# Overlapping the end of the attention output projection with the start of the expert slot pipeline (sync, scalar, tensor and vector streams)

A Trainium2 kernel in raw Bass, reviewed for correctness before it was run.

## The reference

~~~python
import numpy as np
import jax
import jax.numpy as jnp
def _softmax(x, axis=-1):
    return jax.nn.softmax(x, axis=axis)
def _gelu(x):
    return jax.nn.gelu(x, approximate=True)
def _silu(x):
    return jax.nn.silu(x)
def _sigmoid(x):
    return jax.nn.sigmoid(x)
def _layernorm(x, axis=-1, eps=1e-05):
    m = jnp.mean(x, axis=axis, keepdims=True)
    v = jnp.var(x, axis=axis, keepdims=True)
    return (x - m) / jnp.sqrt(v + eps)
def _scatter_add(tgt, idx, src, axis=0):
    return tgt.at[idx].add(src)
def _segment_sum(src, seg, n):
    return jax.ops.segment_sum(src, seg, n)
kernel_name = 'mk_seq_preln_d1_jaxref_r4_7b5705'
def setup_inputs(seed: int=0):
    np.random.seed(seed)
    _w = jnp.asarray
    def _L0_attn_setup():
        import jax, jax.numpy as jnp
        import numpy as np
        D_MODEL = 512
        N_HEADS = 32
        N_KV_HEADS = 8
        D_K = D_MODEL // N_HEADS
        REPS = N_HEADS // N_KV_HEADS
        B, S = (2, 512)
        key = jax.random.key(seed)
        ks = jax.random.split(key, 6)
        sd = 1.0 / np.sqrt(D_MODEL)
        return {'x': jax.random.normal(ks[0], (B, S, D_MODEL), jnp.float32), 'Wq': jax.random.normal(ks[1], (D_MODEL, N_HEADS * D_K), jnp.float32) * sd, 'bq': jnp.zeros((N_HEADS * D_K,), jnp.float32), 'Wk': jax.random.normal(ks[2], (D_MODEL, N_KV_HEADS * D_K), jnp.float32) * sd, 'bk': jnp.zeros((N_KV_HEADS * D_K,), jnp.float32), 'Wv': jax.random.normal(ks[3], (D_MODEL, N_KV_HEADS * D_K), jnp.float32) * sd, 'bv': jnp.zeros((N_KV_HEADS * D_K,), jnp.float32), 'Wo': jax.random.normal(ks[4], (N_HEADS * D_K, D_MODEL), jnp.float32) * sd, 'bo': jnp.zeros((D_MODEL,), jnp.float32)}
    _L0_attn_in = _L0_attn_setup()
    def _L0_ffn_setup():
        import jax, jax.numpy as jnp
        import numpy as np
        NUM_EXPERTS_PER_TOK = 2
        key = jax.random.key(seed)
        k1, k2, k3, k4 = jax.random.split(key, 4)
        B, S, D, O, E = (4, 512, 512, 512, 8)
        x = jax.random.normal(k1, (B, S, D), dtype=jnp.float32)
        gate_w = jax.random.normal(k2, (E, D), dtype=jnp.float32) * (1.0 / np.sqrt(D))
        expert_w = jax.random.normal(k3, (E, O, D), dtype=jnp.float32) * (1.0 / np.sqrt(D))
        expert_b = jax.random.normal(k4, (E, O), dtype=jnp.float32) * 0.01
        return {'x': x, 'gate_w': gate_w, 'expert_w': expert_w, 'expert_b': expert_b}
    _L0_ffn_in = _L0_ffn_setup()
    _d = {'L0_attn_x': _L0_attn_in['x'], 'L0_attn_Wq': _L0_attn_in['Wq'], 'L0_attn_bq': _L0_attn_in['bq'], 'L0_attn_Wk': _L0_attn_in['Wk'], 'L0_attn_bk': _L0_attn_in['bk'], 'L0_attn_Wv': _L0_attn_in['Wv'], 'L0_attn_bv': _L0_attn_in['bv'], 'L0_attn_Wo': _L0_attn_in['Wo'], 'L0_attn_bo': _L0_attn_in['bo'], 'L0_ffn_gate_w': _L0_ffn_in['gate_w'], 'L0_ffn_expert_w': _L0_ffn_in['expert_w'], 'L0_ffn_expert_b': _L0_ffn_in['expert_b']}
    _x0 = _d['L0_attn_x']
    _d['L0_attn_x'] = jax.random.normal(jax.random.fold_in(jax.random.key(seed), 1), (1, 2048, 512), dtype=_x0.dtype)
    del _x0
    return _d
def reference(L0_attn_x, L0_attn_Wq, L0_attn_bq, L0_attn_Wk, L0_attn_bk, L0_attn_Wv, L0_attn_bv, L0_attn_Wo, L0_attn_bo, L0_ffn_gate_w, L0_ffn_expert_w, L0_ffn_expert_b):
    def _L0_attn_ref(x, Wq, bq, Wk, bk, Wv, bv, Wo, bo):
        import jax, jax.numpy as jnp
        import numpy as np
        D_MODEL = 512
        N_HEADS = 32
        N_KV_HEADS = 8
        D_K = D_MODEL // N_HEADS
        REPS = N_HEADS // N_KV_HEADS
        B, S = (2, 512)
        b, s, _ = x.shape
        Q = (x @ Wq + bq).reshape(b, s, N_HEADS, D_K).transpose(0, 2, 1, 3)
        K = (x @ Wk + bk).reshape(b, s, N_KV_HEADS, D_K).transpose(0, 2, 1, 3)
        V = (x @ Wv + bv).reshape(b, s, N_KV_HEADS, D_K).transpose(0, 2, 1, 3)
        K = jnp.repeat(K, REPS, axis=1)
        V = jnp.repeat(V, REPS, axis=1)
        scores = jnp.einsum('bhqd,bhkd->bhqk', Q, K) / jnp.sqrt(jnp.float32(D_K))
        attn = jax.nn.softmax(scores, axis=-1)
        out = jnp.einsum('bhqk,bhkd->bhqd', attn, V)
        out = out.transpose(0, 2, 1, 3).reshape(b, s, N_HEADS * D_K)
        return out @ Wo + bo
    def _L0_ffn_ref(x, gate_w, expert_w, expert_b):
        import jax, jax.numpy as jnp
        import numpy as np
        NUM_EXPERTS_PER_TOK = 2
        B, S, D = x.shape
        xf = x.reshape(B * S, D)
        gate_logits = xf @ gate_w.T
        top_vals, top_idx = jax.lax.top_k(gate_logits, NUM_EXPERTS_PER_TOK)
        w = jax.nn.softmax(top_vals.astype(jnp.float32), axis=-1).astype(x.dtype)
        y_all = jnp.einsum('td,eod->teo', xf, expert_w) + expert_b[None, :, :]
        y_sel = jnp.take_along_axis(y_all, top_idx[:, :, None], axis=1)
        out = jnp.sum(y_sel * w[:, :, None], axis=1)
        return out.reshape(B, S, -1)
    x = L0_attn_x
    x = x + _L0_attn_ref(_layernorm(x, axis=-1), L0_attn_Wq, L0_attn_bq, L0_attn_Wk, L0_attn_bk, L0_attn_Wv, L0_attn_bv, L0_attn_Wo, L0_attn_bo)
    x = x + _L0_ffn_ref(_layernorm(x, axis=-1), L0_ffn_gate_w, L0_ffn_expert_w, L0_ffn_expert_b)
    return x
_drawn_inputs = setup_inputs
def setup_inputs(seed=0):
    import zlib
    import numpy as np
    out = dict(_drawn_inputs(seed))
    spreads = {'L0_attn_bq': (0.0, 0.312),
     'L0_attn_bk': (0.0, 0.8),
     'L0_attn_bv': (0.0, 0.1),
     'L0_attn_bo': (0.0, 0.1)}
    factors = {'L0_ffn_expert_b': 8.0}
    for name, (base, spread) in spreads.items():
        noise = np.random.default_rng([zlib.crc32(name.encode()), seed]).standard_normal(out[name].shape)
        drawn = base * np.exp(spread * noise) if base else spread * noise
        out[name] = jnp.asarray(drawn.astype(out[name].dtype))
    for name, factor in factors.items():
        out[name] = (out[name] * factor).astype(out[name].dtype)
    return out
~~~

## The kernel before

This version passed the check below.

Parts that the change does not touch are left out, as marked.

~~~python
from contextlib import ExitStack
import concourse.bass as bass
from concourse import mybir
ALU = mybir.AluOpType
ACT = mybir.ActivationFunctionType
AX = mybir.AxisListType
F32 = mybir.dt.float32
BF16 = mybir.dt.bfloat16
U32 = mybir.dt.uint32
F32R = mybir.dt.float32r
P = 128
EPS = 1e-5
def preln_attention_moe(nc, x, Wq, bq, Wk, bk, Wv, bv, Wo, bo, gate_w, expert_w, expert_b, out):
    _, T, D = x.shape
    E = gate_w.shape[1]
    KVD = Wk.shape[1]
    DK = 16
    G = KVD // DK
    REP = D // KVD
    KD = D // P
    CH = 512
    NC = T // CH
    TT = CH // P
    NKT = T // P
    NKC = T // CH
    N = G * NC
    SCALE = DK ** -0.5
    CROW = 3 * DK
    ROWS = CROW + 2
    HALVES = (0, 64)
    NQD = NKD = 3 * len(HALVES)
    PROJ = [(0, 0)] + [(0, u) for u in range(1, 5)] + [(c, 0) for c in range(1, NC)]
    EARLY = len(PROJ)
    PROJ += [(c, u) for c in range(1, NC) for u in (1, 2, 4, 3)]
    LAST = len(PROJ) - 1
    PROJ_BANK = [u if p < EARLY else [0, 1, 6, 7][u - 1] for p, (c, u) in enumerate(PROJ)]
    SLOTS = 4
    KSLOTS = 4
    BEHIND = 2
    SPLIT, TURN = 9, 11
    PRING = 16
    UNITS = NKT * REP
    SBANKS = [0, 1, 7]
    RING = [("score", u) for u in range(UNITS)]
    MUNITS = REP * TT * NKC // 2
    AHEAD = MUNITS - 2 * SPLIT
    def maximum_of(i, kt):
        return (i + 1, AHEAD + 2 * kt) if kt < SPLIT else (i + 2, 2 * (kt - SPLIT))
    NS = 2 * T // P + E - 1
    SR = 4
    PADS = E - 1
    NX = E * NKT + PADS
    FILL = 5
    TOK, FIRST, DIFF, RSTD, NMR, W = D, D + 1, D + 2, D + 4, D + 5, D + 6
    NO_TOKEN = 4.0 * T - 1.0
    EARLY_C = 2
    S1 = 2 * EARLY_C * TT - E + 1
    COUNTED = tuple(range(EARLY_C - 1, NC))
    GROUPS = NC - EARLY_C + 1
    S2 = S1 + (NS - S1) // 2
    TRING = 8
    S_EARLY = 2 * EARLY_C * TT + E - 1
    S_NEXT = 2 * (NC - 1) * TT + E - 1
    assert (NS - S1) % 2 == 0
    GV = KVD + E
    BLO = 64
    BROWS = BLO + E
    slots_x = nc.dram_tensor("slots_x", [NX * P, W], F32).ap()
    y_rows = nc.dram_tensor("y_rows", [2 * T, D], F32).ap()
    we_his = nc.dram_tensor("we_his", [E, KD, P, D], F32).ap()
    q_parts = nc.dram_tensor("q_parts", [2, D, T], F32).ap()
    k_parts = nc.dram_tensor("k_parts", [2, KVD, T], F32).ap()
    at_parts = nc.dram_tensor("at_parts", [2, D, T], F32).ap()
    sums_rec = nc.dram_tensor("sums_rec", [REP, CH], F32).ap()
# ... lines 75 to 77 left out
    with ExitStack() as ctx:
        def sb(name, shape, dt=F32):
            return ctx.enter_context(nc.sbuf_tensor(name, shape, dt))
        def in_turn(*turns):
            made = []
            for turn in turns:
                with ExitStack() as stack:
                    made.append([stack.enter_context(nc.sbuf_tensor(name, shape, dt)) for name, shape, dt in turn])
            return made
        def sem(name):
            return ctx.enter_context(nc.semaphore(name))
        bank = ctx.enter_context(nc.psum_tensor("bank", [P, 8, CH], F32))
# ... lines 90 to 105 left out
        steps128 = sb("steps128", [P, 1, NKT])
        slot_no = sb("slot_no", [P, NS - S1, 1])
        pair_no = sb("pair_no", [P, 1, GROUPS * E])
        tok_no = sb("tok_no", [P, NKT])
# ... lines 110 to 119 left out
        SH = 2 * REP * TT
# ... lines 121 to 140 left out
        row_i = sb("row_i", [P, NS], U32)
        gate_d = sb("gate_d", [P, SR, 1])
        gate_s = sb("gate_s", [P, 3, SR, 1])
        gate = sb("gate", [P, SR, 1])
        tok_f = sb("tok_f", [P, SR, 1])
        tok_i = sb("tok_i", [P, TRING, 1], U32)
        (o_hl,), = in_turn([("o_hl", [P, 2, CH], F32R)])
# ... lines 148 to 150 left out
        pair_grid = scratch[:, 128:128 + GROUPS * E * E].rearrange("p (a e j) -> p a e j", a=GROUPS, e=E)
        pair_done = scratch[:, 0:(S2 - S1) * GROUPS * E].rearrange("p (s e) -> p s e", e=GROUPS * E)
        be_raw = rec_b[:, :]
        (negated, parts_q, shift, _, wowc), (lists,) = in_turn(
# ... lines 155 to 159 left out
        grid8 = lists[:, 128:128 + E * E].rearrange("p (e j) -> p e j", e=E)
        done_before = lists[:, 256:256 + S1 * E].rearrange("p (s e) -> p s e", e=E)
        (xT, parts, qf), = in_turn(
            [("xT", [P, NC, KD, CH], F32), ("parts", [P, 5, 2, CH], F32R), ("qf", [P, 5, CH], F32)])
        with nc.sbuf_tensor("we_raw", [P, E, KD, D], F32) as we_raw:
            pass
        we_lo = sb("we_lo", [P, E, KD, D], F32R)
        (wo_raw, wo_hi), (wo_lo,) = in_turn(
            [("wo_raw", [P, KD, D], F32), ("wo_hi", [P, KD, D], F32R)],
            [("wo_lo", [P, KD, D], F32R)])
        xs = sb("xs", [P, SR, W])
        ys = sb("ys", [P, SR, D])
        (_, x_all), (_, q_st, arena_p, k_st, v_all) = in_turn(
            [("x_gap", [P, NKT * (W - D)], F32),
# ... lines 174 to 180 left out
        EA = 3
# ... lines 182 to 189 left out
        AT_PLACE = (0, 1, 2, 1)
# ... lines 191 to 197 left out
        FIN = 3
        N_EARLY, N_NEXT = EARLY_C * TT, (NC - 1) * TT
# ... lines 200 to 251 left out
        shift_dma = sem("shift_dma")
        o_ready = sem("o_ready")
        rec_ready = sem("rec_ready")
        o_dma = sem("o_dma")
# ... lines 256 to 270 left out
        elo_ready = sem("elo_ready")
        wo_full = sem("wo_full")
        x2_ready = sem("x2_ready")
        stats_ready = sem("stats_ready")
# ... lines 275 to 303 left out
        slots_ready = sem("slots_ready")
        list_ready = sem("list_ready")
        fill_dma = sem("fill_dma")
        sc_dma = [sem(f"sc_dma{c}") for c in range(NC)]
        be_zero = sem("be_zero")
        be_dma = sem("be_dma")
        be_ready = sem("be_ready")
        xs_dma = [sem(f"xs_dma{b}") for b in range(SR)]
        xsn_ready = sem("xsn_ready")
        bias_chosen = sem("bias_chosen")
# ... lines 314 to 319 left out
        step_t = sem("step_t")
        y_dma = [sem(f"y_dma{b}") for b in range(SR)]
        fin_dma = [sem(f"fin_dma{b}") for b in range(len(fin))]
        step_f = sem("step_f")
# ... lines 324 to 329 left out
        WO_BANKS, LG_BANK, RK_BANK, XT_BANK = (2, 3, 0, 1), 4, 5, 6
        TURN_WO, WO_GATES = (11, 12), (14, 15)
        LOGITS_AT, BACK_AT, RANKS_AT = {3: 2, 12: 3}, {4: 2, 13: 3}, {7: 2, 15: 3}
        GATES = {3: ("logits", 0), 5: ("back", 0), 7: ("logits", 1), 9: ("ranks", 0), 11: ("back", 1), 14: ("ranks", 1)}
        HEAD, UNROLL = S1 + 1, TRING
        LAPS = (NS - HEAD) // UNROLL
        REST = HEAD + LAPS * UNROLL
        def number(s):
            return s if isinstance(s, int) else HEAD + s[0] * UNROLL + s[1]
        def lap(s):
            return s // SR if isinstance(s, int) else s[0] * (UNROLL // SR) + (HEAD + s[1]) // SR
        def later(s, d):
            return s + d if isinstance(s, int) else (s[0], s[1] + d)
        def ring(s, size=SR):
            return (s if isinstance(s, int) else HEAD + s[1]) % size
        def first_pass(s):
            return isinstance(s, int) and s < SR
        def landed(b, slots):
            return 16 * len(range(b, slots, SR))
        def fin_count(n):
            return 32 * fin_place[:n + 1].count(fin_place[n])
# ... lines 351 to 355 left out
        def _(pool):
# ... lines 357 to 370 left out
            pool.iota(steps128[:, :, :], [[0, 1], [P, NKT]], base=0, channel_multiplier=0,
                      allow_small_or_imprecise_dtypes=True).then_inc(pool_step, 1)
            pool.iota(slot_no[:, :, :], [[1, NS - S1], [0, 1]], base=0, channel_multiplier=0,
                      allow_small_or_imprecise_dtypes=True).then_inc(pool_step, 1)
            pool.iota(region[:, :, :], [[0, TT], [T, E]], base=0, channel_multiplier=0,
# ... lines 376 to 437 left out
            def divide_outputs(i):
                g, qc = (i - 1) // NC, (i - 1) % NC
                pool.wait_ge(o_ready, i + 1)
                for h in range(REP):
                    row = 32 * h + DK
# ... lines 443 to 515 left out
            def place_outputs(s):
                pool.wait_ge(meta_read, s + 1)
                pool.wait_ge(y_evac, SR + s + 1)
                pool.indirect_dma_start(y_rows, bass.IndirectOffsetOnAxis(ap=tok_i[:, s % TRING, :], axis=0),
                                        ys[:, s % SR, :], None, bounds_check=2 * T - 1,
                                        oob_is_err=False).then_inc(y_dma[s % SR], 16)
            for n in range(TT, (NC - 1) * TT):
                scatter(n)
# ... lines 524 to 529 left out
        def _(sp):
# ... lines 531 to 576 left out
            def load_attention(c):
# ... lines 578 to 581 left out
                elif c == 3:
                    sp.wait_ge(wo_full, TT * 2)
                for a in range(2):
                    sp.dma_start(at_hl[c][a][:, :, :].bitcast(F32),
# ... lines 586 to 602 left out
            for i in range(N):
# ... lines 604 to 608 left out
                if i + SLOTS < N:
# ... lines 610 to 613 left out
                    load_queries(i + SLOTS)
            def load_hi(e):
                sp.dma_start(we_hi[:, e, :, :].bitcast(F32), we_his[e].rearrange("k p d -> p k d")).then_inc(hi_dma, 16)
            def load_slots(s):
                b = ring(s)
                if not first_pass(s):
                    wait_first(xt_full, number(s) - SR + 1)
                    wait_first(meta_read, number(s) - SR + 1)
                row = sp.value_load(row_i[0:1, bass.ds(number(s), 1)], min_val=0, max_val=(NX - 1) * P)
                sp.dma_start(xs[:, b, :], slots_x[bass.ds(row, P), :]).then_inc(xs_dma[b], 16)
            def bring_back(n):
                sp.wait_ge(fin_done, fin_before(n))
                for a in range(2):
                    sp.dma_start(fin[fin_place[n]][a], y_t[a][:, n, :]).then_inc(fin_dma[fin_place[n]], 16)
            def store_tile(n):
                sp.wait_ge(fin_done, n + 1)
                sp.dma_start(out_t[:, n, :], x2_all[:, n, 0:D]).then_inc(out_dma, 16)
            assert E == 8 and EA == 3
            load_attention(0)
            load_attention(1)
            sp.wait_ge(eh_dma, 16 * E * KD)
            sp.wait_ge(pv_done, PRING // REP + NKT * N)
            load_attention(2)
            sp.wait_ge(sums_dma, 16 * REP * N)
            load_hi(0)
            sp.wait_ge(recb_dma, 16 * REP * N)
            for e in (1, 2):
                load_hi(e)
            sp.wait_ge(wo_full, TT)
            load_hi(5)
            load_attention(3)
            load_hi(6)
            sp.wait_ge(be_zero, 1)
            for r in (0, BLO):
                sp.dma_start(be_raw[r:r + E, :], expert_b).then_inc(be_dma, 16)
            sp.wait_ge(wo_full, TT * 3)
            for e in (3, 4):
                load_hi(e)
            sp.wait_ge(wo_full, NKT)
            load_hi(7)
            for c in range(EARLY_C):
                sp.wait_ge(sc_dma[c], 32 * TT)
            sp.wait_ge(list_ready, 1)
            for s in range(S1):
                load_slots(s)
            for c in range(EARLY_C, NC):
                sp.wait_ge(sc_dma[c], 32 * TT)
            sp.wait_ge(list_ready, 2)
            FIRST_BACK = S_EARLY + 4
            for s in range(S1, NS):
                if s == S2:
                    sp.wait_ge(list_ready, 3)
                load_slots(s)
                n = s - FIRST_BACK
                if n in (0, N_EARLY):
                    for b in range(SR):
                        sp.wait_ge(y_dma[b], landed(b, S_EARLY if n == 0 else S_NEXT))
                if n >= 0:
                    bring_back(n)
                if n >= 3:
                    store_tile(n - 3)
            assert NS - FIRST_BACK == N_NEXT
            for n in range(N_NEXT - 3, N_NEXT):
                store_tile(n)
            for b in range(SR):
                sp.wait_ge(y_dma[b], landed(b, NS))
            sp.wait_ge(xt_full, NS)
            sp.wait_ge(meta_read, NS)
            for n in range(N_NEXT, NKT):
                bring_back(n)
            for n in range(N_NEXT, NKT):
                store_tile(n)
            sp.wait_ge(out_dma, 16 * NKT)
        @block.scalar
        def _(act):
            for s, n in ((t_evac, 2), (p_ready, 3)):
                act.sem_inc(s, n)
            act.wait_ge(consts, 1)
            act.activation(table_warm[:, 0:1], eps_sb[:, :], ACT.Sqrt)
            act.wait_ge(x_ready, 2)
# ... lines 694 to 726 left out
                evacuate_projection(4 + c)
            for p in range(EARLY, LAST):
                if PROJ[p][1] == 1:
                    act.wait_ge(parts_stored, 16 * p)
                evacuate_projection(p)
                if p == EARLY + 3:
                    act.wait_ge(wo_dma, 16)
                    act.activation(wo_hi[:, :, :], wo_raw[:, :, :], ACT.Copy).then_inc(wo_split, 1)
                    act.activation(table_warm[:, 1:2], eps_sb[:, :], ACT.Exp)
            def copy_outputs(i):
                act.wait_ge(pv_done, PRING // REP + NKT * i)
                act.wait_ge(o_lo, 1 + i)
                act.activation(o_acc[:, :], bank[:, 6, :], ACT.Copy).then_inc(o_ready, 1)
            def round_(i):
                first = isinstance(i, int) and i == 0
                for u in range(UNITS):
                    if first and u == REP + 2:
                        evacuate_projection(LAST)
                    if not first and u == REP * (BEHIND - 1) + 3:
                        copy_outputs(i)
                    act.wait_ge(s_full, UNITS * i + u + 1)
                    if u % REP == 0:
                        act.wait_ge(pv_done, NKT * i + u // REP + 1)
                    act.activation(probs[:, u % PRING, :], bank[:, ring_bank(i, ("score", u)), :],
                                   ACT.Exp, scale=SCALE).then_inc(p_ready, 1)
            for i in range(N):
                round_(i)
            copy_outputs(N)
            def hi(dst, src):
                return act.activation(dst, src, ACT.Copy)
            def logits_evac(k):
                act.wait_ge(lg_full, k + 1)
                act.activation(lgT, bank[:, LG_BANK, :], ACT.Copy).then_inc(lgT_ready, 1)
            def deviation2(n):
                act.wait_ge(var_ready, n + 1)
                act.activation(std2[:, n:n + 1], mv2[:, n, 1:2], ACT.Sqrt, bias=eps_sb[:, 0:1]).then_inc(std2_ready, 1)
            for n in range(NKT):
                if n in LOGITS_AT:
                    logits_evac(LOGITS_AT[n])
                deviation2(n)
            def transposed_hi(s):
                q, b = number(s), ring(s, 2)
                act.wait_ge(xt_full, q + 1)
                hi(x2T_hi[:, b, :, :], bank[:, XT_BANK + b, :].rearrange("p (k s) -> p k s", k=KD)).then_inc(xt_hi, 1)
            def normalise_slots(s):
                b = ring(s)
                act.wait_ge(xs_dma[b], lap(s) * 16 + 16)
                act.activation(xs[:, b, 0:D], xs[:, b, 0:D], ACT.Identity, bias=xs[:, b, NMR:NMR + 1],
                               scale=xs[:, b, RSTD:RSTD + 1]).then_inc(xsn_ready, 1)
            def difference_exp(s):
                b = ring(s)
                act.activation(gate_d[:, b, :], xs[:, b, DIFF:DIFF + 1], ACT.Exp, scale=xs[:, b, RSTD:RSTD + 1]).then_inc(diff_exp, 1)
            def output_evac(s):
                n, b = number(s), ring(s)
                act.wait_ge(y_full, n + 1)
                act.wait_ge(gate_ready, n + 1)
                if not first_pass(s):
                    act.wait_ge(y_dma[b], lap(s) * 16)
                act.activation(ys[:, b, :], bank[:, b, :], ACT.Identity, scale=gate[:, b, :]).then_inc(y_evac, 1)
            def slot_step(s):
                last = isinstance(s, int) and s >= NS - 2
                if not last and s != S1 - 2:
                    normalise_slots(later(s, 2))
                if s != NS - 1:
                    transposed_hi(later(s, 1))
                    difference_exp(later(s, 1))
                output_evac(s)
                if s == S1 - 2:
                    normalise_slots(S1)
            normalise_slots(0)
            normalise_slots(1)
            transposed_hi(0)
            difference_exp(0)
            for s in range(HEAD):
                slot_step(s)
            with act.Fori(0, LAPS) as m:
                for j in range(UNROLL):
                    slot_step((m, j))
            for s in range(REST, NS):
                slot_step(s)
        @block.tensor
        def _(pe):
            pe.wait_ge(ident_ready, 1)
            pe.wait_ge(consts, 6)
            def transpose_chunk(c):
                for t in range(TT):
                    pe.wait_ge(xn_ready, c * TT + t + 1)
                    pe.wait_ge(t_evac, c * TT + t + 1)
                    for k in range(KD):
                        mm = pe.transpose(bank[:, 6 + t % 2, k * P:(k + 1) * P], xn[:, t, k * P:(k + 1) * P], ident[:, :])
                    mm.then_inc(t_full, 1)
            def projection_step(p, k):
                c, u = PROJ[p]
                before_p = [q for q in range(p) if PROJ_BANK[q] == PROJ_BANK[p]]
                if k == 0 and before_p:
                    pe.wait_ge(proj_evac, before_p[-1] + 1)
                w = wk_sb[:, k, :] if u == 0 else wq_sb[:, k, (u - 1) * P:u * P]
                mm = pe.matmul(bank[:, PROJ_BANK[p], :], w, xT[:, c, k, :], start=(k == 0), stop=(k == KD - 1))
                if k == KD - 1:
                    mm.then_inc(proj_full, 1)
            for c in range(NC):
                transpose_chunk(c)
                if c == 0:
                    pe.wait_ge(wk_dma, 16)
                if c == 0:
                    pe.wait_ge(wg_dma, 16)
                    pe.wait_ge(pool_step, 4)
# ... lines 834 to 897 left out
            ALONE = 2
# ... lines 899 to 980 left out
            def attention_step(i, kt):
# ... lines 982 to 989 left out
                def values(part):
                    if kt >= BEHIND:
                        if kt == BEHIND and part == 0:
                            pe.wait_ge(v_ready, i // NC + 1)
                            pe.wait_ge(proj_evac, len(PROJ))
                            pe.wait_ge(o_ready, i + 1)
                        value_product(i, kt - BEHIND, part)
                    elif i > 0:
# ... lines 998 to 1038 left out
            def attention_tile(n):
                c, q = n // TT, slice(n % TT * P, (n % TT + 1) * P)
                pe.wait_ge(at_dma[AT_PLACE[c]], at_count(c))
                if n >= len(WO_BANKS):
                    pe.wait_ge(x2_ready, n - len(WO_BANKS) + 1)
                product(bank[:, WO_BANKS[n % len(WO_BANKS)], :],
                        [lambda k: at_hl[c][0][:, k, q], lambda k: at_hl[c][1][:, k, q]],
                        [lambda k: wo_hi[:, k, :], lambda k: wo_lo[:, k, :]]).then_inc(wo_full, 1)
            for n in range(NKT):
                if n in LOGITS_AT:
                    gate_logits(LOGITS_AT[n])
                attention_tile(n)
                if n in BACK_AT:
                    logits_back(BACK_AT[n])
                if n in RANKS_AT:
                    ranks(RANKS_AT[n])
            def transpose_slots(s):
                q, b, b2 = number(s), ring(s), ring(s, 2)
                pe.wait_ge(xsn_ready, q + 1)
                pe.wait_ge(xt_evac, q + 1)
                for k in range(KD):
                    mm = pe.transpose(bank[:, XT_BANK + b2, k * P:(k + 1) * P], xs[:, b, k * P:(k + 1) * P], ident[:, :])
                mm.then_inc(xt_full, 1)
            def slot_step(s):
                n, b, b2 = number(s), ring(s), ring(s, 2)
                if s == S1:
                    pe.wait_ge(list_ready, 2)
                expert = pe.value_load(expert_i[0:1, bass.ds(n, 1)], min_val=0, max_val=E - 1)
                if s != NS - 1:
                    transpose_slots(later(s, 1))
                pe.wait_ge(xt_evac, 2 + n + 1)
                pe.wait_ge(y_evac, n + 1)
                pe.wait_ge(bias_chosen, n + 1)
                pe.matmul(bank[:, b, :], bias_row[:, b2:b2 + 1].to_broadcast([P, P]), be_hl, start=True, stop=False)
                product(bank[:, b, :], [lambda k: x2T_hi[:, b2, k, :], lambda k: x2T_lo[:, b2, k, :]],
                        [lambda k: we_hi[:, bass.ds(expert, 1), k, :].squeeze(1),
                         lambda k: we_lo[:, bass.ds(expert, 1), k, :].squeeze(1)], first=False).then_inc(y_full, 1)
            pe.wait_ge(x2_ready, NKT)
            pe.wait_ge(o_ready, N + 1)
            pe.wait_ge(elo_ready, E * KD)
            pe.wait_ge(hi_dma, 16 * E)
            pe.wait_ge(be_ready, 1)
            pe.wait_ge(list_ready, 1)
            transpose_slots(0)
            for s in range(HEAD):
                slot_step(s)
            with pe.Fori(0, LAPS) as m:
                for j in range(UNROLL):
                    slot_step((m, j))
            for s in range(REST, NS):
                slot_step(s)
        @block.vector
        def _(dve):
            for s, n in ((pv_done, PRING // REP), (m_done, 2),
                         (shift_dma, 1), (o_lo, 2), (o_ready, 1),
                         (xt_evac, 2), (y_evac, SR)):
                dve.sem_inc(s, n)
            dve.memset(eps_sb[:, :], EPS).then_inc(consts, 1)
            dve.memset(v_cur[:, :, DK:2 * DK], 1.0).then_inc(consts, 1)
            dve.memset(pad_row[:, :], 0.0).then_inc(consts, 1)
            dve.memset(wg_sb[:, :, :], 0.0).then_inc(consts, 1)
            dve.wait_ge(consts, 4)
            dve.memset(pad_row[:, TOK:TOK + 1], NO_TOKEN).then_inc(consts, 1)
            dve.wait_ge(ident_ready, 1)
            dve.reduce_sum(quarters[:, :], ident[:, :].rearrange("p (k e) -> p e k", e=32), AX.X).then_inc(consts, 1)
            def chain(s, base):
                n = [0]
                def link(ins):
                    n[0] += 1
                    ins.then_inc(s, 1)
                    dve.wait_ge(s, base + n[0])
                    dve.sem_inc(dve_passed, 1)
                return link
            STEPS_N = TT * 2 + 1
            def normalise_chunk(c):
                link = chain(step_n, STEPS_N * c)
                for t in range(TT):
                    dve.wait_ge(x_ready, t + 1 if c == 0 else TT + c)
                    link(dve.bn_stats(stats[:, t, :], x_all[:, bass.ds(c * TT + t, 1), :].squeeze(1)))
                for t in range(TT):
# ... lines 1119 to 1204 left out
            def choose_second(k):
# ... lines 1206 to 1211 left out
                dve.reduce_sum(chosen_sum[:, k + 1, :], chosen[:, 0:(k + 1) * TT, :].rearrange("p n e -> p e n"),
                               AX.X).then_inc(sum_ready, 1)
            def place_rows(k):
                dve.wait_ge(rank_full, k + 1)
                rank = bank[:, RK_BANK, P + k * TT * E:P + (k + 1) * TT * E].rearrange("p (n e) -> p n e", e=E)
# ... lines 1217 to 1224 left out
            def list_out(first, n):
                mine = slice(first, first + n)
                link(dve.tensor_scalar(row_i[:, mine], expert_f[:, 1, mine], float(P), None, ALU.mult))
                link(dve.tensor_scalar(expert_rev[:, mine], expert_f[:, 0, mine], -1.0, float(E), ALU.mult, ALU.add))
                dve.tensor_scalar(expert_i[:, mine], expert_f[:, 0, mine], float(E - 1), None, ALU.min).then_inc(list_ready, 1)
            def tiles_for(out_, rows):
                all_ = [P, E, NKT]
# ... lines 1232 to 1234 left out
            def full_tiles():
                mine, left, of = slice(0, S1), [P, S1, E], tiles_of[:, 0, :]
                link(dve.tensor_scalar(tiles_of[:, 2, :], have[:, :], -float(P - 1), None, ALU.add))
                tiles_for(of, tiles_of[:, 2, :])
                link(dve.tensor_tensor(grid8[:, :, :], of.unsqueeze(1).to_broadcast([P, E, E]), upto[:, :, :], ALU.mult))
                link(dve.reduce_sum(tiles_of[:, 3, :], grid8[:, :, :], AX.X))
                link(dve.tensor_tensor(done_before[:, :, :], tiles_of[:, 3:4, :].to_broadcast(left),
                                       slot_no[:, 0:S1, :].to_broadcast(left), ALU.is_le))
                link(dve.reduce_sum(expert_f[:, 0, mine], done_before[:, :, :], AX.X))
                link(dve.tensor_tensor(done_before[:, :, :], done_before[:, :, :], of.unsqueeze(1).to_broadcast(left),
                                       ALU.mult))
                link(dve.reduce_sum(expert_f[:, 1, mine], done_before[:, :, :], AX.X))
                link(dve.scalar_tensor_tensor(expert_f[:, 1, mine], expert_f[:, 0, mine], float(NKT),
                                              expert_f[:, 1, mine], ALU.mult, ALU.subtract))
                link(dve.tensor_tensor(expert_f[:, 1, mine], expert_f[:, 1, mine], slot_no[:, 0:S1, 0], ALU.add))
                list_out(0, S1)
            def full_tiles_taken():
                of = tiles_of[:, 0, :]
                link(dve.tensor_tensor(tiles_of[:, 1, :], of, tiles_of[:, 3, :], ALU.subtract))
                link(dve.tensor_scalar(tiles_of[:, 1, :], tiles_of[:, 1, :], float(S1), 0.0, ALU.add, ALU.max))
                link(dve.tensor_tensor(pair_of[:, 1, 0, :], tiles_of[:, 1, :], of, ALU.min))
                tiles_for(pair_of[:, 1, 1, :], have[:, :])
            def next_tiles():
                tiles_for(pair_of[:, 1, 2, :], have[:, :])
            def other_tiles(part, lo=S1, hi=NS):
                mine, left = slice(lo, hi), [P, hi - lo, GROUPS * E]
                of, first, upto_pair = pair_of[:, 0], pair_of[:, 1], pair_of[:, 2]
                number_ = slot_no[:, lo - S1:hi - S1, :]
                flat = lambda pairs: pairs.rearrange("p a e -> p (a e)").unsqueeze(1).to_broadcast(left)
                if part == 0:
# ... lines 1265 to 1303 left out
            def take_gates():
                both = bank[:, RK_BANK, 0:KD * 32].rearrange("p (k e) -> p k e", k=KD)
                dve.wait_ge(ww_full, 1)
                dve.tensor_copy(wowc[:, :, :], both).then_inc(ww_ready, 1)
            def logits_evac(k):
                dve.wait_ge(lg_full, k + 1)
                if k > 0:
# ... lines 1311 to 1336 left out
            lower_wo()
            logits_evac(0)
            reciprocal_sums(N - 1)
            choose_first(0)
            choose_second(0)
            logits_evac(1)
            place_rows(0)
            choose_first(1)
            choose_second(1)
            place_rows(1)
            dve.wait_ge(shift_dma, 1 + 128 * N)
            full_tiles()
            full_tiles_taken()
            def residual_add(n):
                tile = x2_all[:, n, 0:D]
                dve.wait_ge(wo_full, n + 1)
                dve.wait_ge(xb_ready, n + 1)
                dve.tensor_tensor(tile, bank[:, WO_BANKS[n % len(WO_BANKS)], :], tile, ALU.add).then_inc(x2_ready, 1)
            def statistics(n):
                dve.wait_ge(x2_ready, n + 1)
                dve.bn_stats(stats2[:, :], x2_all[:, n, 0:D]).then_inc(stats_ready, 1)
                dve.wait_ge(stats_ready, n + 1)
                dve.bn_aggr(mv2[:, n, :], stats2[:, :]).then_inc(var_ready, 1)
            def scaling(n):
                rstd2, nmr2 = x2_all[:, n, RSTD:RSTD + 1], x2_all[:, n, NMR:NMR + 1]
                dve.wait_ge(std2_ready, n + 1)
                dve.reciprocal(rstd2, std2[:, n:n + 1]).then_inc(rstd_ready, 1)
                dve.wait_ge(rstd_ready, n + 1)
                dve.scalar_tensor_tensor(nmr2, mv2[:, n, 0:1], -1.0, rstd2, ALU.mult, ALU.mult).then_inc(nmr_ready, 1)
            def biases_zero():
                dve.wait_ge(o_norm, N)
                dve.memset(be_raw, 0.0).then_inc(be_zero, 1)
            def biases_split():
                lower = slice(BLO, BROWS)
                dve.wait_ge(be_dma, 32)
                dve.wait_ge(o_dma, 16 * REP * N)
                link(dve.tensor_copy(be_hl, be_raw))
                dve.tensor_tensor(be_hl[lower, :], be_raw[lower, :], be_hl[lower, :].bitcast(F32),
                                  ALU.subtract).then_inc(be_ready, 1)
            for n in range(NKT):
                residual_add(n)
                statistics(n)
                if n == 0:
                    reciprocal_sums(N)
                scaling(n)
                if n == 4:
                    choose_first(2)
                if n == 5:
                    choose_second(2)
                if n == 7:
                    place_rows(2)
                    next_tiles()
                if n == 8:
                    biases_zero()
                if n == 12:
                    choose_first(NC - 1)
                    choose_second(NC - 1)
            place_rows(NC - 1)
            biases_split()
            def transposed_lo(s):
                q, b = number(s), ring(s, 2)
                dve.wait_ge(xt_hi, q + 1)
                dve.tensor_tensor(x2T_lo[:, b, :, :], bank[:, XT_BANK + b, :].rearrange("p (k s) -> p k s", k=KD),
                                  x2T_hi[:, b, :, :], ALU.subtract).then_inc(xt_evac, 1)
            def row_gates(s):
                n, b = number(s), ring(s)
                dve.wait_ge(diff_exp, n + 1)
                dve.tensor_scalar(gate_s[:, 0, b, :], gate_d[:, b, :], 1.0, None, ALU.add).then_inc(step_w, 1)
                dve.scalar_tensor_tensor(gate_s[:, 1, b, :], xs[:, b, FIRST:FIRST + 1], expert_rev[:, bass.ds(n, 1)],
                                         gate_d[:, b, :], ALU.is_equal, ALU.max).then_inc(step_w, 1)
                dve.tensor_scalar(tok_f[:, b, :], xs[:, b, FIRST:FIRST + 1], expert_rev[:, bass.ds(n, 1)], float(T),
                                  ALU.not_equal, ALU.mult).then_inc(step_t, 1)
                dve.wait_ge(step_t, n + 1)
                dve.tensor_tensor(tok_i[:, ring(s, TRING), :], tok_f[:, b, :], xs[:, b, TOK:TOK + 1],
                                  ALU.add).then_inc(meta_read, 1)
                dve.wait_ge(step_w, n * 3 + 2)
                dve.reciprocal(gate_s[:, 2, b, :], gate_s[:, 0, b, :]).then_inc(step_w, 1)
                dve.wait_ge(step_w, n * 3 + 3)
                dve.tensor_tensor(gate[:, b, :], gate_s[:, 1, b, :], gate_s[:, 2, b, :], ALU.mult).then_inc(gate_ready, 1)
            def add_rows(n):
                place = fin_place[n]
                first, second = fin[place]
                tile = x2_all[:, n, 0:D]
                dve.wait_ge(fin_dma[place], fin_count(n))
                dve.tensor_tensor(first, first, second, ALU.add).then_inc(step_f, 1)
                dve.wait_ge(step_f, n + 1)
                dve.tensor_tensor(tile, tile, first, ALU.add).then_inc(fin_done, 1)
            def choose_bias(s):
                dve.tensor_tensor(bias_row[:, s % 2:s % 2 + 1], expert_f[:, 0, s:s + 1], my_expert[:, :],
                                  ALU.is_equal).then_inc(bias_chosen, 1)
            def slot_step(s):
                if s != NS - 1:
                    if s > 0:
                        dve.wait_ge(y_full, s)
                    choose_bias(s + 1)
                    transposed_lo(s + 1)
                    row_gates(s + 1)
            dve.wait_ge(list_ready, 1)
            choose_bias(0)
            transposed_lo(0)
            row_gates(0)
            PARTS_AT, PARTS2_AT = (0, 1, 2, 3), (8, 10, 12)
            ADD_AT = [S_EARLY + 2 + n for n in range(N_EARLY)] + [S_NEXT + 4 + n for n in range(TT)]
            for s in range(NS):
                slot_step(s)
                if s in PARTS_AT:
                    other_tiles(PARTS_AT.index(s), S1, S2)
                if s == PARTS_AT[-1]:
                    dve.wait_ge(list_ready, 2)
                if s in PARTS2_AT:
                    other_tiles(1 + PARTS2_AT.index(s), S2, NS)
                if s == PARTS2_AT[-1]:
                    dve.wait_ge(list_ready, 3)
                if s in ADD_AT:
                    add_rows(ADD_AT.index(s))
            for n in range(N_NEXT, NKT):
                add_rows(n)
_INS = ["L0_attn_x", "L0_attn_Wq", "L0_attn_bq", "L0_attn_Wk", "L0_attn_bk", "L0_attn_Wv", "L0_attn_bv",
        "L0_attn_Wo", "L0_attn_bo", "L0_ffn_gate_w", "L0_ffn_expert_w", "L0_ffn_expert_b"]
def kernel(**inputs):
    import numpy as np
    import concourse.bacc as bacc
    from concourse.bass_utils import run_bass_kernel_spmd
    nc = bacc.Bacc("TRN2", target_bir_lowering=False, num_devices=1)
    arrays, args = {}, []
    for name in _INS:
        a = np.asarray(inputs[name])
        if name == "L0_ffn_expert_w":
            a = a.transpose(0, 2, 1)
        if name == "L0_ffn_gate_w":
            a = a.T
        if name in ("L0_attn_bq", "L0_attn_bk"):
            a = a.reshape(-1, P).T
        a = np.ascontiguousarray(a)
        arrays[f"in_{name}"] = a
        args.append(nc.dram_tensor(f"in_{name}", a.shape, mybir.dt.from_np(a.dtype), kind="ExternalInput").ap())
    out = nc.dram_tensor("out_y", arrays["in_L0_attn_x"].shape, F32, kind="ExternalOutput").ap()
    preln_attention_moe(nc, *args, out)
# ... lines 1475 to 1477 left out
~~~

## The change

The change fills the bubble between the last attention output tiles and the first expert slot. The sync engine fetches the first four slots as soon as the first two chunks are scattered. The scalar engine normalises slots 0 and 1 before its last three deviations, and the tensor engine transposes slot 0 without waiting for every residual. The vector engine batches the last three residual adds, statistics and scalings, and places the last chunk's rows after slot 0's operands are ready.

~~~diff
--- before.py
+++ after.py
@@ -648,14 +648,16 @@
                 sp.dma_start(be_raw[r:r + E, :], expert_b).then_inc(be_dma, 16)
             sp.wait_ge(wo_full, TT * 3)
             for e in (3, 4):
                 load_hi(e)
-            sp.wait_ge(wo_full, NKT)
-            load_hi(7)
             for c in range(EARLY_C):
                 sp.wait_ge(sc_dma[c], 32 * TT)
             sp.wait_ge(list_ready, 1)
-            for s in range(S1):
+            for s in range(SR):
+                load_slots(s)
+            sp.wait_ge(wo_full, NKT)
+            load_hi(7)
+            for s in range(SR, S1):
                 load_slots(s)
             for c in range(EARLY_C, NC):
                 sp.wait_ge(sc_dma[c], 32 * TT)
             sp.wait_ge(list_ready, 2)
@@ -759,12 +761,8 @@
                 act.activation(lgT, bank[:, LG_BANK, :], ACT.Copy).then_inc(lgT_ready, 1)
             def deviation2(n):
                 act.wait_ge(var_ready, n + 1)
                 act.activation(std2[:, n:n + 1], mv2[:, n, 1:2], ACT.Sqrt, bias=eps_sb[:, 0:1]).then_inc(std2_ready, 1)
-            for n in range(NKT):
-                if n in LOGITS_AT:
-                    logits_evac(LOGITS_AT[n])
-                deviation2(n)
             def transposed_hi(s):
                 q, b = number(s), ring(s, 2)
                 act.wait_ge(xt_full, q + 1)
                 hi(x2T_hi[:, b, :, :], bank[:, XT_BANK + b, :].rearrange("p (k s) -> p k s", k=KD)).then_inc(xt_hi, 1)
@@ -792,10 +790,15 @@
                     difference_exp(later(s, 1))
                 output_evac(s)
                 if s == S1 - 2:
                     normalise_slots(S1)
-            normalise_slots(0)
-            normalise_slots(1)
+            for n in range(NKT):
+                if n in LOGITS_AT:
+                    logits_evac(LOGITS_AT[n])
+                if n == NKT - 3:
+                    normalise_slots(0)
+                    normalise_slots(1)
+                deviation2(n)
             transposed_hi(0)
             difference_exp(0)
             for s in range(HEAD):
                 slot_step(s)
@@ -1072,15 +1075,15 @@
                 pe.matmul(bank[:, b, :], bias_row[:, b2:b2 + 1].to_broadcast([P, P]), be_hl, start=True, stop=False)
                 product(bank[:, b, :], [lambda k: x2T_hi[:, b2, k, :], lambda k: x2T_lo[:, b2, k, :]],
                         [lambda k: we_hi[:, bass.ds(expert, 1), k, :].squeeze(1),
                          lambda k: we_lo[:, bass.ds(expert, 1), k, :].squeeze(1)], first=False).then_inc(y_full, 1)
+            pe.wait_ge(o_ready, N + 1)
+            pe.wait_ge(list_ready, 1)
+            transpose_slots(0)
             pe.wait_ge(x2_ready, NKT)
-            pe.wait_ge(o_ready, N + 1)
             pe.wait_ge(elo_ready, E * KD)
             pe.wait_ge(hi_dma, 16 * E)
             pe.wait_ge(be_ready, 1)
-            pe.wait_ge(list_ready, 1)
-            transpose_slots(0)
             for s in range(HEAD):
                 slot_step(s)
             with pe.Fori(0, LAPS) as m:
                 for j in range(UNROLL):
@@ -1372,9 +1375,9 @@
                 dve.wait_ge(o_dma, 16 * REP * N)
                 link(dve.tensor_copy(be_hl, be_raw))
                 dve.tensor_tensor(be_hl[lower, :], be_raw[lower, :], be_hl[lower, :].bitcast(F32),
                                   ALU.subtract).then_inc(be_ready, 1)
-            for n in range(NKT):
+            for n in range(NKT - 3):
                 residual_add(n)
                 statistics(n)
                 if n == 0:
                     reciprocal_sums(N)
@@ -1390,10 +1393,15 @@
                     biases_zero()
                 if n == 12:
                     choose_first(NC - 1)
                     choose_second(NC - 1)
-            place_rows(NC - 1)
+            for n in range(NKT - 3, NKT):
+                residual_add(n)
             biases_split()
+            for n in range(NKT - 3, NKT):
+                statistics(n)
+            for n in range(NKT - 3, NKT):
+                scaling(n)
             def transposed_lo(s):
                 q, b = number(s), ring(s, 2)
                 dve.wait_ge(xt_hi, q + 1)
                 dve.tensor_tensor(x2T_lo[:, b, :, :], bank[:, XT_BANK + b, :].rearrange("p (k s) -> p k s", k=KD),
@@ -1434,8 +1442,9 @@
             dve.wait_ge(list_ready, 1)
             choose_bias(0)
             transposed_lo(0)
             row_gates(0)
+            place_rows(NC - 1)
             PARTS_AT, PARTS2_AT = (0, 1, 2, 3), (8, 10, 12)
             ADD_AT = [S_EARLY + 2 + n for n in range(N_EARLY)] + [S_NEXT + 4 + n for n in range(TT)]
             for s in range(NS):
                 slot_step(s)
~~~

## The check

The check is the build for the chip, then a run in the instruction-level simulator with its race detector on. The run must end, and the outputs must be finite and agree with the reference within bounds. The ways it can end:

A. it passes
B. a data race: two accesses to the same memory (SBUF, PSUM or DRAM) that nothing orders, a PSUM bank conflict among them
C. a semaphore race: a wait that different increments can meet, or an increment or clear that is not ordered with a wait and can change what the wait sees
D. deadlock or hang: instructions wait on each other for ever, whether the build finds the cycle, the simulator stops, or the run times out
E. NaN or inf turns up in an output or on the way
F. wrong values: finite, but they differ from the reference by more than the check allows
G. a read of memory that was never written or still holds another tile's data, or an access out of bounds
H. the build refuses the kernel: no space, an operand or instruction that the hardware rules do not allow, or a check of the builder such as low-precision accumulation
I. the chip stops the program with an error

## The review, before the run

**SBUF under `xs` (least trust).** The helper `in_turn` closes its `ExitStack` after each turn, so the next allocation takes the same bytes. `we_raw`, opened with `pass` and followed by `we_lo`, relies on the same behaviour.
- `wo_raw` and `wo_hi` are allocated and freed, then `wo_lo` is allocated and freed. `xs = sb("xs", [P, SR, W])` follows directly, with no omitted line between.
- Call the base A. `wo_lo` is 4·512·4 = 8192 bytes at A, and `wo_hi` is A+8192 to A+16384.
- W = 518, so `xs` is 4·518·4 = 8288 bytes from A. It covers all of `wo_lo` and the first 96 bytes of `wo_hi`. Slot 0 alone (2072 bytes) covers `wo_lo[:, 0, :]` and the start of k = 1.

Every `attention_tile(n)` up to n = 15 reads `wo_lo[:, k, :]` and `wo_hi[:, k, :]`, and signals `wo_full`. The old order put `sp.wait_ge(wo_full, NKT)` before every `load_slots`. That wait looks as if it belongs to `load_hi(7)`, but it also kept the slot loads off the weights.

Now `for s in range(SR): load_slots(s)` runs first. What precedes it:
- `wo_full >= 12`, which covers tiles 0 to 11;
- `sc_dma[0]` and `sc_dma[1]`, which need scaled rows only up to n = 7;
- `list_ready >= 1`, raised by `full_tiles()` before the residual loop.

First-pass slots skip the two waits inside `load_slots`. Nothing orders the four DMA writes after the weight reads of tiles 12 to 15. On the scalar engine, `normalise_slots(0)` at n = 13 also writes `xs` in place. It has consumed `var_ready` only up to 13, so tiles 14 and 15 at least may still be reading. If timing overlaps, the low weights become activations of order one and the last chunk is badly wrong. The unordered pair exists either way.

**`stats2`.** This is a single buffer. `statistics(13..15)` now run back to back. Previously `scaling(n)` waited for `std2_ready`, which follows `bn_aggr(n)`. Now the next `bn_stats` overwrites `stats2` with no wait on `var_ready`. This is a same-engine write after read, a weaker suspicion that points the same way.

**Deadlock.** No cycle found.
- ACT blocks at n = 13 on `xs_dma[0]` and `xs_dma[1]`; SP needs only earlier tiles and scatters of chunks 0 and 1.
- PE tiles 13 to 15 need `x2_ready` 10 to 12, and DVE has already given 13.
- The logits copy for chunk 3 (n = 12) precedes the new ACT wait. `choose_second(NC - 1)` precedes residuals 13 to 15, so `ranks(3)` can run.
- `place_rows(NC - 1)` now follows `row_gates(0)`. That needs slot 0 only, from chunks 0 and 1, and still precedes `other_tiles` part 0 at s = 0.

**Counts.** `x2_ready`, `stats_ready`, `var_ready`, `rstd_ready` and `nmr_ready` still rise in order of n to 16. `xsn_ready` order is unchanged, `hi_dma` still reaches 16·8, and `xs_dma[b]` gets one 16 per pass.

**PSUM.** `transpose_slots(0)` writes bank 6, whose last reader is `copy_outputs(N)`, and PE waits `o_ready >= N + 1`. The remaining residual adds use banks 0 to 3. The late `place_rows` reads bank 5, which the slot loop does not touch. The bias matmul and `y` products still come after `x2_ready >= NKT`.

**`ys`, `be_hl`, `bias_row`.** `ys` overlaps `wo_hi`, but it is written only after `y_full`, so after all tiles. `be_ready` still gates PE, and `choose_bias` is unchanged.

**Indices and content.** Slots 0 to 3 are below S1 = 9, and `row_i` for them is complete at `list_ready` 1. Their rows are full tiles from chunks 0 and 1. Shapes and dtypes do not change.

Chances: A 7%, B 83%, C 2%, D 2%, E 1%, F 4%, G 1%, H 0%, I 0%.

Forecast: B.

## The result

The version failed with a data race.

~~~text
RaceCondition: Single-core race (core 0)
WRITE(xs) without proper synchronization with prior op READ(wo_lo) which is PE instruction #8685, but this WRITE is only synchronized with PE instructions through #8628. The current op is SDMA packets on HWDGE queue of SP (qSPDynamicHW) engines 0,1,2,3,4,5,6,7,8,9,10,11,12,13,14,15 (#546 on engine 0).
Prior Instruction I-20950 :  PE Matmult out=[dt.float32@bank_set+512:[[4096, 128], [1, 512]]] in=[dt.float32r@wo_lo_set:[[2048, 128], [1, 512]], dt.float32r@at_hi1_set+384:[[2048, 128], [1, 128]]] start_tensor_calc=False stop_tensor_calc=False tile_size=(128, 128) tile_position=(0, 0) 
Current Instruction I-2481 :  SP DMACopy out=[dt.float32@xs_set:[[2072, 128], [1, 518]], R64[SP_bcreg0_lo:SP_bcreg0_hi]] in=[dt.float32@slots_x_set:R[SP_tmp_2479][[518, 128], [1, 518]], R64[SP_bcreg0_lo:SP_bcreg0_hi]] queue=qSPDynamicHW mode=Copy oob_is_err=True cce_op=AluOpType.bypass single_packet=False ant_dge_precooked=True  update:S[xs_dma0]+=16
~~~

## The repair

A later version passed the same check. Against the failing version:

~~~diff
--- before.py
+++ after.py
@@ -643,26 +643,26 @@
             load_hi(5)
             load_attention(3)
             load_hi(6)
             sp.wait_ge(be_zero, 1)
             for r in (0, BLO):
                 sp.dma_start(be_raw[r:r + E, :], expert_b).then_inc(be_dma, 16)
             sp.wait_ge(wo_full, TT * 3)
             for e in (3, 4):
                 load_hi(e)
+            sp.wait_ge(wo_full, NKT)
             for c in range(EARLY_C):
                 sp.wait_ge(sc_dma[c], 32 * TT)
             sp.wait_ge(list_ready, 1)
-            for s in range(SR):
+            for s in range(2):
                 load_slots(s)
-            sp.wait_ge(wo_full, NKT)
             load_hi(7)
-            for s in range(SR, S1):
+            for s in range(2, S1):
                 load_slots(s)
             for c in range(EARLY_C, NC):
                 sp.wait_ge(sc_dma[c], 32 * TT)
             sp.wait_ge(list_ready, 2)
             FIRST_BACK = S_EARLY + 4
             for s in range(S1, NS):
                 if s == S2:
                     sp.wait_ge(list_ready, 3)
                 load_slots(s)
@@ -1351,18 +1351,20 @@
             full_tiles()
             full_tiles_taken()
             def residual_add(n):
                 tile = x2_all[:, n, 0:D]
                 dve.wait_ge(wo_full, n + 1)
                 dve.wait_ge(xb_ready, n + 1)
                 dve.tensor_tensor(tile, bank[:, WO_BANKS[n % len(WO_BANKS)], :], tile, ALU.add).then_inc(x2_ready, 1)
             def statistics(n):
                 dve.wait_ge(x2_ready, n + 1)
+                if n > 0:
+                    dve.wait_ge(var_ready, n)
                 dve.bn_stats(stats2[:, :], x2_all[:, n, 0:D]).then_inc(stats_ready, 1)
                 dve.wait_ge(stats_ready, n + 1)
                 dve.bn_aggr(mv2[:, n, :], stats2[:, :]).then_inc(var_ready, 1)
             def scaling(n):
                 rstd2, nmr2 = x2_all[:, n, RSTD:RSTD + 1], x2_all[:, n, NMR:NMR + 1]
                 dve.wait_ge(std2_ready, n + 1)
                 dve.reciprocal(rstd2, std2[:, n:n + 1]).then_inc(rstd_ready, 1)
                 dve.wait_ge(rstd_ready, n + 1)
                 dve.scalar_tensor_tensor(nmr2, mv2[:, n, 0:1], -1.0, rstd2, ALU.mult, ALU.mult).then_inc(nmr_ready, 1)
~~~

## Which parts matter

Each of these was run through the same check:

- only the part of the repair at lines 652 to 652 (from `for c in range(EARLY_C):`) of the failing version: failed with a data race ("RaceCondition: Single-core race (core 0) / WRITE(stats2) without proper synchronization with prior op READ(stats2) which is DVE instruction #1385, but this WRITE is only synchronized with DVE instructions through #1384. / Prior Instruction I-23537 : DVE BNStatsAggregate wait:S[stats_ready]>=14 out=[dt.float32@mv2_set+26:[[32, 128], [1, 2]]] in=[dt.float32@stats2_set:[[6, 128], [1, 6]]]  update:S[var_ready]++1")
- only the part of the repair at lines 655 to 659 (from `for s in range(SR):`) of the failing version: failed with a data race, as before
- only the part of the repair at lines 1360 to 1360 (from `dve.bn_stats(stats2[:, :], x2_all[:, n, 0:D]).then_inc(stats_ready, 1)`) of the failing version: failed with a data race, as before
- the repair without its part at lines 652 to 652 (from `for c in range(EARLY_C):`) of the failing version: failed with a data race, as before
- the repair without its part at lines 655 to 659 (from `for s in range(SR):`) of the failing version: passed the check
- the repair without its part at lines 1360 to 1360 (from `dve.bn_stats(stats2[:, :], x2_all[:, n, 0:D]).then_inc(stats_ready, 1)`) of the failing version: failed with a data race ("RaceCondition: Single-core race (core 0) / WRITE(stats2) without proper synchronization with prior op READ(stats2) which is DVE instruction #1385, but this WRITE is only synchronized with DVE instructions through #1384. / Prior Instruction I-23536 : DVE BNStatsAggregate wait:S[stats_ready]>=14 out=[dt.float32@mv2_set+26:[[32, 128], [1, 2]]] in=[dt.float32@stats2_set:[[6, 128], [1, 6]]]  update:S[var_ready]++1")

## Why

**The shared bytes.** The helper `in_turn` opens each turn's tensors in a `with ExitStack() as stack:` that closes before the next turn, so later allocations reuse the bytes. `wo_lo` is the last such turn before `xs = sb("xs", [P, SR, W])`, and the tool confirms that `xs` and `wo_lo` share memory. The row for slot 0 is 518 floats, 2072 bytes per partition. It covers `wo_lo[:, 0, :]`, which is 2048 bytes.

**The two accesses.** The reader writes `bank_set+512`, which is bank 1, and `WO_BANKS` is `(2, 3, 0, 1)`, so n % 4 is 3. SP had waited for `wo_full` at `TT * 3` = 12, which covers tiles 3, 7 and 11. That leaves tile 15, reading `wo_lo` at k = 0.

The writer updates `xs_dma0` at the start of `xs`, so its ring place is 0. Of the loads placed ahead of the `NKT` wait, only s = 0 has that place.

**The missing order.** Before the change `sp.wait_ge(wo_full, NKT)` stood ahead of every `load_slots`. The change put `for s in range(SR):` in front of it. `first_pass(s)` is true for s < 4, so `load_slots` skips its own waits. The last waits left ahead of the DMA are `wo_full` 12, `sc_dma` of chunks 0 and 1, and `list_ready` 1. None of these needs tile 15. This agrees with the message "this WRITE is only synchronized with PE instructions through #8628".

**The second race.** `stats2` is one buffer. In the old loop `scaling(n)` stood between two calls of `statistics` and waited for `std2_ready`. ACT raises that only after `var_ready`, so `bn_aggr(n)` had finished before the next `bn_stats`.

The change runs `statistics(13)` to `statistics(15)` back to back. DVE waits for `stats_ready` 14, which orders `bn_stats(13)`. Nothing waits for `bn_aggr(13)` before `bn_stats(14)` overwrites its input. The second message names that reader: `mv2_set+26` is 2 · 13, with `wait:S[stats_ready]>=14`.

**What removes them.**
- Line 652 puts `sp.wait_ge(wo_full, NKT)` back ahead of the slot loads. Alone, it cleared the `xs` message and exposed the `stats2` one. The repair without it failed on `xs` as before.
- At line 1360, `dve.wait_ge(var_ready, n)` holds each `bn_stats` until the previous `bn_aggr` is done. The repair without it failed on `stats2`. Alone it left the `xs` race.
- Lines 655 to 659 load two slots instead of four before `load_hi(7)` and drop the later wait. They did nothing for either race: alone they failed as before, and the repair without them passed.

Lines 652 and 1360 together are therefore enough, and that combination was run. `bn_aggr`, the reader of `stats2`, raises `var_ready` itself, and the tile's `product` that the named matmul belongs to raises `wo_full`, so both waits cure the races rather than quiet the checker. The price of line 652 is that the slot fetch again waits for the last output tile. The early transpose, the batched tail and the moved `place_rows` all remain.

**Not settled.** No run shows what values the failing version would produce. `normalise_slots(0)` also wrote `xs` early, but its fetch now follows the wait, and no message names it. Whether `load_hi(7)` itself needs the `NKT` wait is not shown: the two versions that had no `NKT` wait ahead of it stopped on the `xs` race.

## On a chip

The `xs` race can do harm on a chip: the DMA may put activation rows over `wo_lo` while the last tiles still read it, and the Trainium skill's "Trainium Architecture — The Big Picture" calls unsynchronised access to the same memory a real hazard. Whether the times overlap is not shown. For `stats2`, the skill's "VectorE: DVE Perf Modes" measures stale same-engine reads after writes but not a write overtaking a read, so harm there is not shown.

## The review in hindsight

The review was right in letter and cause. The deciding step was to lay out the `in_turn` allocations and then notice of the old `wo_full` wait that "it also kept the slot loads off the weights". The tool named the same pair, `xs` over `wo_lo`, and the read falls in tile 15, inside the range "tiles 12 to 15" that the review gave.

One real flaw is the weight given to `stats2`. The review found the missing wait on `var_ready` exactly, then called it "a weaker suspicion that points the same way" because both accesses are on one engine. It was a complete second race that fails the check by itself. The code pointed to this: the stream puts `dve.wait_ge(stats_ready, n + 1)` between two DVE instructions, so program order on that engine was not being relied on for that pair.

A smaller point: at n = 13 ACT's `var_ready` count of 13 covers tiles only up to 12, so tile 13 also belonged with "tiles 14 and 15 at least".

## What to carry to other kernels

Before moving work ahead of a wait, list every buffer that the moved work touches, including those that share its bytes through scoped allocation. A wait that seems to serve its neighbour may be the only guard of a reused region. When an interleaved loop is split into batches, look for single buffers whose reuse was ordered only by a wait in the step moved out. Treat a same-engine overwrite on DVE without a wait or an explicit drain as a race in its own right under this checker, and look for the second race after finding the first.
